# A change to a kernel

A Trainium2 kernel in Tile. Each change is traced through the code before it is run; then its result is given, and at the end why.

## The kernel

This version passes the check below.

~~~python
from collections import namedtuple
from contextlib import ExitStack
from math import ceil, sqrt
import concourse.bass as bass
import concourse.tile as tile
from concourse import mybir
from concourse._compat import with_exitstack
F32 = mybir.dt.float32
BF16 = mybir.dt.bfloat16
I32 = mybir.dt.int32
U8 = mybir.dt.uint8
AF = mybir.ActivationFunctionType
OP = mybir.AluOpType
AX = mybir.AxisListType
PSUM = bass.MemoryType.PSUM
DRAM = bass.MemoryType.DRAM
DVE = mybir.EngineType.DVE
SP = mybir.EngineType.SP
Part = namedtuple("Part", "tensor others")
P = 128
D = 64
HE = 256
GE = 2 * HE
W = 42
DW = D + W
PIECES = 3
NB = 512
K = 4
AHEAD = 14
LOADS = 5
SPREADS = 5
PREPARE = 5
BEHIND = 5
CLOSE = 12
BLOCK_STEPS = ((2, 3, 4, 4, 6, 7, 8, 9, 10, 14), (2, 3, 3, 4, 5, 6, 7, 8, 9, 10), (1, 2, 1, 2, 3))
ROWS = (0, 9)
READ = 8
ROWS_FROM = -1
READY = (5, 7)
LANDED = 4
COLUMNS = 8
COLUMNS_FROM = 8
XH_PARTS = 4
CUTOFF = 5.0
EPS = 1e-5
LN2 = 0.6931471805599453
BIG = 30.0
def node_blocks(N):
    first = N % NB
    assert N > NB and first % 2 == 0 and first <= HE
    sizes = ([first] if first else []) + [NB] * (N // NB)
    return [(sum(sizes[:i]), n) for i, n in enumerate(sizes)]
def block_steps(N, NG):
    steps = []
    for at, n in node_blocks(N):
        share = sqrt(min(1.0, (at + n) / N))
        spread = sqrt(share * (1.0 - share) / (NG * GE))
        steps.append(ceil(NG * (share + SPREADS * spread)))
    return steps
def slots_by_rows(NG):
    slots = []
    for queue in range(2):
        if not ROWS[queue]:
            continue
        n = 0
        for g in range(READY[queue], NG - 2):
            if (g - READY[queue] - ROWS_FROM + 1) * ROWS[queue] >= (n + 1) * P:
                slots.append((queue, g, K - 1 - queue))
                n += 1
    return slots
def slots_by_columns(NG):
    slots = []
    for g in range(NG - 2):
        if (g - 3 - COLUMNS_FROM + 1) * COLUMNS >= (len(slots) + 1) * P:
            slots.append((g, 1))
    return slots
def column_columns(NG):
    return -(-len(slots_by_columns(NG)) // COLUMNS) * COLUMNS
def row_columns(NG):
    queues = [queue for queue, _, _ in slots_by_rows(NG)]
    return [-(-queues.count(queue) // READ) * READ for queue in range(2)]
@with_exitstack
def gnn_resnorm_kernel(ctx: ExitStack, tc: tile.TileContext, a: dict, out: bass.AP, E: int):
    nc = tc.nc
    x = a["x"]
    N = x.shape[0]
    NG = a["eT"].shape[1]
    NR = a["dst_h"].shape[1]
    NH = 2 * NG
    NCH = a["xT"].shape[1]
    NBL = -(-N // NB)
    WIDE = max(NBL * NB, N - 1 + W)
    assert NCH * P >= N - 1 + W and NR * P >= NH and 8 * D * N < 2**24
    REST = LOADS + 2
    rows_base = nc.sbuf_base + -nc.sbuf_base % 32
    nc.alloc_sbuf_tensor("rows", [P, 4 * P], F32)
    const = ctx.enter_context(tc.tile_pool(name="const", bufs=1))
    dram = ctx.enter_context(tc.tile_pool(name="dram", bufs=1, space=DRAM))
    loads = ctx.enter_context(tc.tile_pool(name="loads", bufs=LOADS + 2))
    work = ctx.enter_context(tc.tile_pool(name="work", bufs=2))
    psum = ctx.enter_context(tc.tile_pool(name="psum", bufs=2, space=PSUM))
    def z_tile():
        return psum.tile([P, 2, NB], F32, name="z")
    def gh_tile():
        return psum.tile([P, NB], F32, name="gh")
    def tx_tile():
        return psum.tile([P, NB], F32, name="tx")
    low_d = dram.tile([NR, P], F32, name="low_d")
    row_d = dram.tile([PIECES, 4 * D], BF16, name="row_d")
    table = dram.tile([P * NCH, 2 * D], F32, name="table")
    src_i = const.tile([P, NG, K], I32, name="src_i")
    rel = const.tile([P, NG, K], F32, name="rel")
    cut = const.tile([P, NG, K], F32, name="cut")
    base_i = const.tile([33, NR * P], I32, name="base_i")
    far_i = const.tile([1, 1], I32, name="far_i")
    sums = const.tile([P, WIDE], F32, name="sums")
    sizes = {"ident": P, "least": NR, "wnb": 2 * D, "iota": K * W, "we1": 2 * D, "we2": 2 * D, "wn2": D,
             "ws1": 4 * D, "ws2": 2 * D, "bs1": 1}
    consts = const.tile([P, sum(sizes.values())], F32, name="consts")
    packed, at = {}, 0
    for name, n in sizes.items():
        packed[name] = consts[:, at : at + n]
        at += n
    FIRST = P + NR + 2 * D
    ident, least, wn2 = packed["ident"], packed["least"], packed["wn2"]
    wnb = packed["wnb"][: D + 1, :]
    iota = packed["iota"].rearrange("p (k w) -> p k w", k=K)
    we1, we2, ws2 = (packed[name].rearrange("p (h d) -> p h d", h=2) for name in ("we1", "we2", "ws2"))
    ws1 = packed["ws1"].rearrange("p (q o d) -> p q o d", q=2, o=2)
    one = const.tile([P, 1], F32, name="one")
    half = const.tile([P, 1], F32, name="half")
    eps = const.tile([P, 1], F32, name="eps")
    ones3 = const.tile([PIECES, HE], BF16, name="ones3")
    be3 = const.tile([PIECES, 2, D], BF16, name="be3")
    row3 = const.tile([PIECES, 2, K, D], BF16, name="row3")
    rs3 = const.tile([PIECES, K, D], BF16, name="rs3")
    half_n = a["xh"].shape[1]
    by_columns = {slot: n for n, slot in enumerate(slots_by_columns(NG))}
    columns_i = const.tile([P, column_columns(NG)], I32, name="columns_i")
    sides_i = const.tile([P, len(by_columns) * P], I32, name="sides_i")
    sides = sides_i.bitcast(F32)
    sign = const.tile([P, 1], F32, name="sign")
    border = const.tile([P, 1], F32, name="border")
    wn1_twice = const.tile([P, 2 * D], F32, name="wn1_twice")
    wns = const.tile([DW, REST, 2, 2 * D], F32, name="wns")
    xgs, xrs, eTs = {}, {}, {}
    made = {}
    def note(key, ins):
        made.setdefault(key, []).append(ins)
        return ins
    def behind(ins, *keys):
        for key in keys:
            for other in made.get(key, []):
                tc.add_manual_dep(ins.ins, other.ins.name,
                                  mybir.DependencyInfo(mybir.DependencyClass.Sync, mybir.DependencyReason.DATA),
                                  reason="one place of a step takes its waits")
    slots = slots_by_rows(NG)
    by_rows = {(g, k): n for n, (_, g, k) in enumerate(slots)}
    columns_of = row_columns(NG)
    rows_i = const.tile([P, sum(columns_of)], I32, name="rows_i")
    queues = (nc.sync, nc.scalar)
    firsts = (0, len([1 for queue, _, _ in slots if queue == 0]), len(slots))
    landed = [[tc.alloc_semaphore(f"rows{queue}_{i}") for i in range(LANDED)] for queue in range(2)]
    x_bytes = x.rearrange("(o n) d -> o (n d)", o=1).bitcast(U8)
    table_bytes = table.rearrange("(o n) d -> o (n d)", o=1).bitcast(U8)
    def arrived(g, k):
        n = by_rows[g, k]
        queue = slots[n][0]
        n -= firsts[queue]
        return landed[queue][n % LANDED], 16 * P * (n // LANDED + 1)
    def padding(g, k):
        return g * GE + k % 2 * HE + k // 2 * P >= E
    def gather(g):
        xg = loads.tile([P, K, P], F32, name="xg", bufs=AHEAD + BEHIND)
        xgs[g] = xg
        for k in range(K):
            if (g, k) in by_rows:
                continue
            if padding(g, k) or (g, k) in by_columns:
                nc.vector.memset(xg[:, k, :D], 0.0)
                continue
            note(("gather", g), nc.gpsimd.indirect_dma_start(
                out=xg[:, k, :D], out_offset=None, in_=x,
                in_offset=bass.IndirectOffsetOnAxis(ap=src_i[:, g, k : k + 1], axis=0)))
    def rows_left(queue):
        return (firsts[queue + 1] - firsts[queue]) * P - fetched[queue]
    def read_rows(i, queue, count):
        count = min(count, rows_left(queue))
        while i >= ROWS_FROM and len(row_at[queue]) < count:
            q, p = divmod(fetched[queue] + len(row_at[queue]), READ * P)
            assert p % READ == 0
            at = queue * columns_of[0] + q * READ
            row_at[queue] += nc.values_load_multi_w_load_instructions(
                rows_i[p // READ : p // READ + 1, at : at + READ], engines=[queues[queue].engine], min_val=0,
                max_val=4 * D * (N - 1), skip_runtime_bounds_check_because="src holds rows of x")[1]
    def fetch(i, queue, count):
        for _ in range(min(count, rows_left(queue)) if i >= ROWS_FROM else 0):
            n, r = divmod(fetched[queue], P)
            n += firsts[queue]
            _, g, k = slots[n]
            if r == 0:
                row_tiles[n, "in"], xrs[g, k] = row_tile(queue, n), row_tile(queue, n)
            ins = queues[queue].dma_start(row_tiles[n, "in"][r : r + 1, :D].bitcast(U8),
                                          x_bytes[:, bass.ds(row_at[queue].pop(0), 4 * D)])
            tc.no_tile_sem_insts.add(ins.ins.name)
            ins.then_inc(arrived(g, k)[0], 16)
            if r == 0:
                behind(ins, ("rows read", n - 2))
            fetched[queue] += 1
    row_at, row_tiles, fetched = [[], []], {}, [0, 0]
    def row_tile(queue, n):
        return nc.alloc_sbuf_tensor_at(f"xr{queue}_{n % 2}", [P, P], F32,
                                       offset=rows_base + (2 * queue + n % 2) * 4 * P).ap()
    bases = {}
    def load(g):
        old = ("scatter", g - LOADS - 4)
        if g % 2 == 0:
            n = min(2, NG - g)
            both = loads.tile([P, 2, HE], F32, name="eT", bufs=4)
            behind(note(("load", g), nc.sync.dma_start(both[:, :n], a["eT"][:, g : g + n, :])), old)
            for j in range(n):
                eTs[g + j] = both[:, j]
            _, at = nc.values_load_multi_w_load_instructions(
                base_i[32:33, 2 * g : 2 * g + 4], engines=[SP], min_val=0, max_val=8 * D * (N - 1),
                skip_runtime_bounds_check_because="they were clamped to these bounds")
            bases[g], bases[g + 1] = at[:2], at[2:]
        for h in range(2):
            behind(note(("load", g), nc.sync.dma_start(
                wns[D:DW, g % REST, h, :].bitcast(U8),
                table_bytes[:, bass.ds(bases[g][h], 8 * D * W)].rearrange("o (w f) -> (o w) f", w=W))), old)
    column_tiles, chosen_columns, columns_done = {}, {}, [0]
    def columns(i, pool):
        n = columns_done[0]
        if i < COLUMNS_FROM or n >= len(by_columns) * P:
            return
        p, q = (n // COLUMNS) % P, n // (COLUMNS * P) * COLUMNS
        _, at = nc.values_load_multi_w_load_instructions(
            columns_i[p : p + 1, q : q + COLUMNS], engines=[DVE], min_val=0, max_val=half_n - 1,
            skip_runtime_bounds_check_because="src holds rows of x")
        slot = list(by_columns)[n // P]
        if n % P == 0:
            column_tiles[slot] = pool.tile([P, P], F32, name="column", bufs=1)
        for j in range(COLUMNS):
            nc.vector.tensor_copy(column_tiles[slot][:, n % P + j : n % P + j + 1], xh[:, bass.ds(at[j], 1)])
        columns_done[0] += COLUMNS
        if columns_done[0] % P == 0:
            chosen_columns[slot] = pool.tile([P, P], F32, name="chosen", bufs=1)
            nc.vector.scalar_tensor_tensor(chosen_columns[slot], sides[:, n // P * P : (n // P + 1) * P], border,
                                           column_tiles[slot], OP.is_ge, OP.mult)
    xTs, zs, us, ss, ghs, hs, msgs, scs = ({} for _ in range(8))
    def onehot(g):
        last = nc.vector.tensor_tensor(xgs[g][:, :, D:DW], iota, rel[:, g, :].to_broadcast([P, K, W]), OP.is_equal)
        for k in range(K):
            if (g, k) in by_rows:
                last = nc.vector.tensor_copy(xrs[g, k][:, D:DW], xgs[g][:, k, D:DW])
                behind(last, ("rows read", by_rows[g, k] - 2))
        note(("onehot", g), last)
    def transposes(g, *needs):
        tx = tx_tile()[:DW].rearrange("f (k e) -> f k e", k=K)
        for k in range(K):
            if (g, k) in by_rows:
                ins = nc.tensor.transpose(tx[:, k, :], xrs[g, k][:, :DW], ident)
                note(("rows read", by_rows[g, k]), ins.wait_op(*arrived(g, k), "sem-ge"))
            else:
                ins = nc.tensor.transpose(tx[:, k, :], xgs[g][:, k, :DW], ident)
            if k == 0:
                behind(ins, *needs)
        xTs[g] = tx
    def xcopy(g):
        xT = work.tile([DW, K, P], F32, name="xT", bufs=3)
        note(("xcopy", g), nc.scalar.copy(xT, xTs[g]))
        xTs[g] = xT.rearrange("f (t h) e -> f h t e", h=2)
    def layer1_bias(g, *needs):
        zs[g] = z_tile()
        first = nc.tensor.matmul(zs[g][:, 0, :HE], be3.rearrange("q h d -> q (h d)"), ones3, start=True, stop=False,
                                 skip_group_check=True)
        behind(first, *needs)
    def layer1_edge(g):
        nc.tensor.matmul(zs[g][:, 0, :HE], we1.rearrange("a h d -> a (h d)"), eTs[g], start=False, stop=True,
                         skip_group_check=True)
    def layer1_node(g):
        for h in range(2):
            zn = zs[g][:, h, HE * (1 - h) : HE * (2 - h)]
            chosen = [t for t in range(2) if (g, 2 * t + h) in by_columns]
            nc.tensor.matmul(zn, wns[:, g % REST, h, :], xTs[g][:, h], start=True, stop=not chosen,
                             skip_group_check=True)
            for t in chosen:
                nc.tensor.matmul(zn[:, t * P : (t + 1) * P], wn1_twice, chosen_columns[g, 2 * t + h], start=False,
                                 stop=True, skip_group_check=True)
    def z_of(g):
        return zs[g].rearrange("p b e -> p (b e)")[:, : 3 * HE]
    every, edge, node = slice(0, 3 * HE), slice(0, HE), slice(HE, 3 * HE)
    def exps(g, part=every):
        if part.start == 0:
            us[g] = work.tile([P, 3 * HE], F32, name="u")
        nc.scalar.activation(us[g][:, part], z_of(g)[:, part], AF.Exp)
    def logs(g, part=every):
        nc.scalar.activation(us[g][:, part], us[g][:, part], AF.Ln, bias=one)
    def softplus(g, part=every):
        if part.start == 0:
            ss[g] = work.tile([P, 3, 2, P], F32, name="s", bufs=3)
        nc.vector.scalar_tensor_tensor(ss[g].rearrange("p i t e -> p (i t e)")[:, part], us[g][:, part], BIG,
                                       z_of(g)[:, part], OP.min, OP.max)
    def layer2_bias(g):
        gh = gh_tile()
        nc.tensor.matmul(gh, ones3[:, :P], row3.rearrange("q i k d -> q (i k d)"), start=True, stop=False,
                         skip_group_check=True)
        ghs[g] = gh.rearrange("p (i k d) -> p i k d", i=2, k=K)
    def layer2_edge(g):
        v = ghs[g].rearrange("p i (t h) d -> p i t h d", t=2)
        for t in range(2):
            nc.tensor.matmul(v[:, 0, t], ss[g][:, 0, t, :], we2, start=False, stop=False, skip_group_check=True)
    def layer2_node(g):
        for h in range(2):
            for t in range(2):
                nc.tensor.matmul(ghs[g][:, 1, 2 * t + h, :], ss[g][:, 1 + h, t, :], wn2, start=False,
                                 stop=h == 1 and t == 1, skip_group_check=True)
    def layer2(g):
        layer2_edge(g)
        layer2_node(g)
    def hcut(g):
        hs[g] = work.tile([P, K, D], F32, name="h")
        nc.vector.tensor_mul(hs[g], ghs[g][:, 1], cut[:, g, :].to_broadcast([P, K, D]))
    def message(g):
        msgs[g] = work.tile([P, K, D], F32, name="msg", bufs=3)
        nc.vector.tensor_mul(msgs[g], ghs[g][:, 0], hs[g])
    def scatter(g, sc):
        for t in range(2):
            ins = nc.tensor.matmul(sc, msgs[g][:, 2 * t : 2 * t + 2, :].rearrange("p h f -> p (h f)"),
                                   xgs[g][:, 2 * t : 2 * t + 2, D:DW], start=t == 0, stop=t == 1, skip_group_check=True)
        note(("scatter", g), ins)
        scs[g] = sc
    window_at = {}
    def window_bases(g):
        _, window_at[g] = nc.values_load_multi_w_load_instructions(
            base_i[0:1, 2 * g : 2 * g + 2], engines=[DVE], min_val=0, max_val=N - 1,
            skip_runtime_bounds_check_because="they were clamped to these bounds")
    def window(g):
        if g not in window_at:
            window_bases(g)
        for h in range(2):
            part = sums[h * D : (h + 1) * D, bass.ds(window_at[g][h], W)]
            nc.vector.tensor_add(part, part, scs[g][h * D : (h + 1) * D, h * W : (h + 1) * W])
    def node_block(first, n, pool):
        nq = -(-n // HE)
        p = min(P, n // 2)
        t = {}
        rows = slice(first, first + n)
        def tile3(name):
            return pool.tile([P, 2, 2, D], F32, name=name, bufs=3)[:p, :nq]
        def small(name):
            return pool.tile([P, 2, 2], F32, name=name, bufs=2)[:p, :nq]
        def hidden(z):
            t["z"] = z[:, :HE]
            for q in range(nq):
                nc.tensor.matmul(t["z"], ws1[:, q].rearrange("f o d -> f (o d)"),
                                 sums[:, first + q * HE : first + (q + 1) * HE], start=q == 0, stop=q == nq - 1,
                                 skip_group_check=True)
        def fetch():
            t["y"] = tile3("y")
            nc.sync.dma_start(t["y"], x[rows, :].rearrange("(q p k) d -> p q k d", q=nq, k=2))
        def center():
            mean = small("mean")
            nc.vector.tensor_reduce(mean, t["y"], AX.X, OP.add)
            nc.vector.scalar_tensor_tensor(t["y"], mean.to_broadcast([p, nq, 2, D]), -1.0 / D, t["y"], OP.mult, OP.add)
        def clamp():
            t["l"], t["zb"] = (pool.tile([P, HE], F32, name=name, bufs=2) for name in ("l_s", "zb"))
            nc.vector.tensor_scalar(t["l"], t["z"], packed["bs1"], BIG, OP.add, OP.min)
            nc.vector.tensor_scalar(t["zb"], t["z"], packed["bs1"], None, OP.add)
        def logs():
            nc.scalar.activation(t["l"], t["l"], AF.Exp)
            nc.scalar.activation(t["l"], t["l"], AF.Ln, bias=half, scale=0.5)
        def ssp():
            nc.vector.scalar_tensor_tensor(t["l"], t["zb"], -LN2, t["l"], OP.add, OP.max)
        def layer2(z):
            slots = t["l"].rearrange("f (p k) -> f k p", k=2)
            t["u"] = z[:p, :HE].rearrange("p (q k d) -> p q k d", q=2, k=2)
            nc.tensor.matmul(z[:p, :HE], ones3[:, :p], rs3.rearrange("q k d -> q (k d)"), start=True,
                             stop=False, skip_group_check=True)
            for k in range(2):
                nc.tensor.matmul(t["u"][:, :, k, :], slots[:, k, :p], ws2, start=False, stop=k == 1,
                                 skip_group_check=True)
        def add():
            nc.vector.scalar_tensor_tensor(t["y"], t["y"], 2.0, t["u"][:, :nq], OP.mult, OP.add)
        def square():
            t["y2"] = tile3("y2")
            nc.scalar.activation(t["y2"], t["y"], AF.Square)
        def variance():
            t["v"] = small("var")
            nc.vector.tensor_reduce(t["v"], t["y2"], AX.X, OP.add)
        def root():
            t["r"] = small("rstd")
            nc.scalar.activation(t["r"], t["v"], AF.Ln, bias=eps[:p], scale=1.0 / D)
            nc.scalar.activation(t["r"], t["r"], AF.Exp, scale=-0.5)
        def scale():
            v, r = small("scaled"), t["r"]
            nc.vector.tensor_scalar(v, t["v"], 1.0 / D, EPS, OP.mult, OP.add)
            nc.vector.tensor_mul(v, v, r)
            nc.vector.scalar_tensor_tensor(v, v, -0.5, r, OP.mult, OP.mult)
            nc.vector.scalar_tensor_tensor(r, v, 1.5, r, OP.add, OP.mult)
            nc.vector.tensor_mul(t["y"], t["y"], r.to_broadcast([p, nq, 2, D]))
        def store():
            nc.sync.dma_start(out[rows, :].rearrange("(q p k) d -> p q k d", q=nq, k=2), t["y"])
        return [Part(None, fetch), Part(hidden, clamp), Part(None, logs), Part(None, center), Part(None, ssp),
                Part(layer2, add), Part(None, square), Part(None, variance), Part(None, root), Part(None, scale),
                Part(None, store)]
    def node_part(part):
        if part.tensor:
            part.tensor(gh_tile())
        part.others()
    with tc.manual_schedule():
        cols = a["src_l"].rearrange("p (g k) -> p g k", k=K)
        nc.sync.dma_start(src_i[:, :AHEAD, :], cols[:, :AHEAD, :])
        nc.sync.dma_start(src_i[:, AHEAD:, :], cols[:, AHEAD:, :])
        with tc.tile_pool(name="prep", bufs=1) as prep:
            dst_h = prep.tile([P, NR, HE], I32, name="dst_h")
            nc.sync.dma_start(dst_h, a["dst_h"])
            nc.scalar.dma_start(consts[:, :FIRST], a["consts"][:, :FIRST])
            PARTS = 7
            assert NCH % (2 * PARTS) == 0 and K < NCH // (2 * PARTS) <= 2 * K and NCH * P <= WIDE
            CP = NCH // PARTS
            xT = sums[: D + 1, : NCH * P].rearrange("d (c p) -> d c p", p=P)
            def load_x(i):
                nc.sync.dma_start(xT[:, i * CP : (i + 1) * CP, :], a["xT"][:, i * CP : (i + 1) * CP, :])
            for i in range(3):
                load_x(i)
            nc.sync.dma_start(rows_i, a["rows"])
            nc.sync.dma_start(columns_i, a["columns"])
            nc.sync.dma_start(sides_i, a["sides"].partition_broadcast(P))
            dist = cut.rearrange("p g k -> p (g k)")
            nc.sync.dma_start(dist, a["dist_l"])
            dst_i = rel.bitcast(I32)
            nc.sync.dma_start(dst_i.rearrange("p g k -> p (g k)"), a["dst_l"])
            for g in range(AHEAD):
                gather(g)
            nc.vector.memset(one, 1.0)
            nc.vector.memset(half, 0.5)
            nc.vector.memset(eps, EPS)
            nc.vector.memset(ones3, 1.0)
            nln2 = prep.tile([P, 1], F32, name="nln2")
            nc.vector.memset(nln2, -LN2)
            steep = prep.tile([P, 1], F32, name="steep")
            nc.vector.memset(steep, 5.0 * (CUTOFF - 1.5))
            brow = prep.tile([1, 4, D], F32, name="brow")
            nc.scalar.dma_start(brow.rearrange("o i d -> o (i d)"), a["biases"])
            nc.scalar.dma_start(consts[:, FIRST:], a["consts"][:, FIRST:])
            nc.scalar.dma_start(wns[:D].rearrange("f r h o -> f (r h) o"),
                                a["Wn1"][:D, :].rearrange("f (r o) -> f r o", r=1).to_broadcast([D, 2 * REST, 2 * D]))
            for h in range(2):
                nc.scalar.dma_start(wn1_twice[h * D : (h + 1) * D, :], a["Wn1"][:D, :])
                nc.vector.memset(sign[h * D : (h + 1) * D], 2.0 * h - 1.0)
                nc.vector.memset(border[h * D : (h + 1) * D], float(half_n if h else 1 - half_n))
            dst_f = dst_h.bitcast(F32)
            nc.vector.tensor_copy(dst_f, dst_h)
            low = prep.tile([P, NR], F32, name="low")
            nc.vector.tensor_reduce(low, dst_f, AX.X, OP.min)
            nc.vector.tensor_scalar(low, low, 0.0, float(N - 1), OP.max, OP.min)
            ps = gh_tile()
            nc.tensor.transpose(ps[:NR, :P], low, ident)
            lowT = prep.tile([NR, P], F32, name="lowT")
            nc.vector.tensor_copy(lowT, ps[:NR, :P])
            nc.scalar.dma_start(low_d, lowT)
            base_b = prep.tile([P, NR * P], F32, name="base_b")
            nc.scalar.dma_start(base_b, low_d.rearrange("r p -> (r p)").partition_broadcast(P))
            high = prep.tile([P, NR], F32, name="high")
            nc.vector.tensor_reduce(high, dst_f, AX.X, OP.max)
            nc.vector.tensor_sub(high, high, low)
            nc.vector.tensor_scalar(high, high, float(1 - W), None, OP.add)
            early = prep.tile([P, NR], F32, name="early")
            nc.vector.tensor_sub(early, least, low)
            nc.vector.tensor_max(high, high, early)
            span = prep.tile([P, 1], F32, name="span")
            nc.vector.tensor_reduce(span, high, AX.X, OP.max)
            ps = gh_tile()
            nc.tensor.transpose(ps[:1, :P], span, ident)
            far = prep.tile([1, 1], F32, name="far")
            nc.vector.tensor_reduce(far, ps[:1, :P], AX.X, OP.max)
            nc.vector.tensor_scalar(far_i, far, 0.0, None, OP.is_gt)
            ps = gh_tile()
            for i, w in enumerate((we2[:D, 0, :], wn2)):
                n = w.shape[0]
                nc.tensor.matmul(ps[:1, i * D : (i + 1) * D], nln2[:n], w, start=True, stop=True)
            nc.vector.tensor_add(brow[:, 1:3, :], brow[:, 1:3, :], ps[:1, : 2 * D].rearrange("o (i d) -> o i d", d=D))
            mean = prep.tile([P, 3], F32, name="mean_w")
            nc.vector.tensor_reduce(mean[:, :2], ws2, AX.X, OP.add)
            nc.vector.tensor_reduce(mean[:1, 2:], brow[:, 3, :], AX.X, OP.add)
            nc.vector.scalar_tensor_tensor(ws2, mean[:, :2].to_broadcast([P, 2, D]), -1.0 / D, ws2, OP.mult, OP.add)
            nc.vector.scalar_tensor_tensor(brow[:, 3, :], mean[:1, 2:].to_broadcast([1, D]), -1.0 / D, brow[:, 3, :],
                                           OP.mult, OP.add)
            pieces = prep.tile([1, PIECES, 4 * D], BF16, name="pieces")
            rest = brow.rearrange("o i d -> o (i d)")
            for q in range(PIECES):
                nc.vector.tensor_copy(pieces[:, q, :], rest)
                if q < PIECES - 1:
                    nc.vector.tensor_sub(rest, rest, pieces[:, q, :])
            nc.scalar.dma_start(row_d.rearrange("(o q) f -> o q f", o=1), pieces)
            rows = prep.tile([PIECES, 4, D], BF16, name="rows")
            nc.scalar.dma_start(rows.rearrange("q i d -> q (i d)"), row_d)
            for i in range(3, PARTS):
                load_x(i)
            by_node = table.rearrange("(p c) f -> p c f", c=NCH)
            for i in range(PARTS):
                for c in range(i * CP, (i + 1) * CP, CP // 2):
                    m = CP // 2
                    ps = z_tile().rearrange("p b (k f) -> p (b k) f", k=K)
                    for k in range(m):
                        nc.tensor.matmul(ps[:, k, :], xT[:, c + k, :], wnb, start=True, stop=True)
                    tb = prep.tile([P, m, 2 * D], F32, name="tb", bufs=6)
                    nc.scalar.copy(tb[:, :K, :], ps[:, :K, :])
                    nc.vector.tensor_copy(tb[:, K:, :], ps[:, K:m, :])
                    nc.sync.dma_start(by_node[:, c : c + m], tb)
                    nc.vector.memset(sums[:, c * P : WIDE if c + m == NCH else (c + m) * P], 0.0)
                if i == 1:
                    nc.vector.tensor_copy(base_i[:1], base_b[:1])
                    nc.vector.tensor_scalar(base_i[32:33], base_b[32:33], float(8 * D), None, OP.mult)
                    nc.vector.tensor_scalar(rows_i, rows_i, float(4 * D), None, OP.mult)
                    upper = prep.tile([P, column_columns(NG)], F32, name="upper")
                    nc.vector.tensor_scalar(upper, columns_i, float(half_n), float(-half_n), OP.is_ge, OP.mult)
                    nc.vector.tensor_tensor(columns_i, columns_i, upper, OP.add)
                    nc.vector.tensor_scalar(sides, sides_i, sign, None, OP.mult)
                    for k in range(2):
                        nc.vector.tensor_copy(be3[:, k, :], rows[:, 0, :])
                    for k in range(K):
                        nc.vector.tensor_copy(row3[:, :, k, :], rows[:, 1:3, :])
                        nc.vector.tensor_copy(rs3[:, k, :], rows[:, 3, :])
                if i == 2:
                    nc.scalar.activation(dist, dist, AF.Sigmoid, bias=steep, scale=-5.0)
                    nc.scalar.preload_act_table_set("natural_log_exp_and_others")
                    nc.vector.tensor_copy(rel, dst_i)
                    for t in range(2):
                        r = rel[:, :, 2 * t : 2 * t + 2]
                        nc.vector.tensor_sub(r, r, base_b[:, :NH].rearrange("p (g h) -> p g h", h=2))
        with tc.tile_pool(name="finish", bufs=1) as finish:
            xh = finish.tile([P, half_n], F32, name="xh")
            blocks = list(zip(node_blocks(N), block_steps(N, NG)))
            last = NG - 1
            parts, begun, complete, rest = {}, None, 0, []
            def at(f, g, *more):
                if 0 <= g < NG:
                    f(g, *more)
            def behind_by(i):
                close = last - CLOSE
                return [g for g in ([i - 2] if i <= close else []) + ([i - 1] if i >= close else []) if g >= 0]
            for g in range(LOADS - 1):
                load(g)
            for g in range(2):
                onehot(g)
            for i in range(-1, last - 1):
                now = parts.pop(i, [])
                early = [part for part in now if part.tensor]
                at(load, i + LOADS)
                if 0 <= i < XH_PARTS:
                    part = slice(half_n * i // XH_PARTS, half_n * (i + 1) // XH_PARTS)
                    nc.sync.dma_start(xh[:, part], a["xh"][:, part])
                if i >= 0:
                    at(gather, i + AHEAD)
                transposes(i + 1, ("load", i + 1), ("gather", i + 1), ("onehot", i + 1))
                xcopy(i + 1)
                read_rows(i, 1, ROWS[1])
                fetch(i, 1, ROWS[1] - 6)
                layer1_bias(i + 1)
                at(layer2_bias, i)
                for n, g in enumerate(behind_by(i)):
                    scatter(g, zs[i + 1][:, 1, HE + 2 * n * W : HE + 2 * (n + 1) * W])
                layer1_edge(i + 1)
                layer1_node(i + 1)
                exps(i + 1)
                fetch(i, 1, 3)
                logs(i + 1)
                fetch(i, 1, 3)
                for g in behind_by(i):
                    window(g)
                at(layer2, i)
                for part in early:
                    part.tensor(tx_tile())
                at(hcut, i)
                at(message, i)
                softplus(i + 1)
                for part in early:
                    part.others()
                at(onehot, i + 3)
                columns(i, finish)
                for part in now:
                    if not part.tensor:
                        part.others()
                complete = i
                if blocks and complete >= blocks[0][1] - PREPARE and not begun:
                    begun = node_block(*blocks[0][0], finish)
                    begun.pop(0).others()
                if blocks and complete >= blocks[0][1]:
                    steps = next(steps for steps in BLOCK_STEPS if i + steps[-1] < last - 1)
                    for n, part in zip(steps, begun):
                        parts.setdefault(i + n, []).append(part)
                    rest = begun[len(steps) :]
                    blocks.pop(0)
                    begun = None
            assert len(blocks) == 1 and begun and not parts
            begun.pop(2).others()
            transposes(last, ("load", last), ("gather", last), ("onehot", last))
            xcopy(last)
            layer1_bias(last)
            layer2_bias(last - 1)
            scatter(last - 2, zs[last][:, 1, HE : HE + 2 * W])
            layer1_edge(last)
            layer1_node(last)
            for some in (edge, node):
                exps(last, some)
                logs(last, some)
            square, variance, root, scale, store = (part.others for part in rest)
            square()
            window(last - 2)
            for g in range(last - 1, last + 1):
                window_bases(g)
            layer2(last - 1)
            layer2_bias(last)
            softplus(last, edge)
            layer2_edge(last)
            softplus(last, node)
            layer2_node(last)
            hcut(last - 1)
            message(last - 1)
            scatter(last - 1, tx_tile()[:, : 2 * W])
            variance()
            root()
            hcut(last)
            message(last)
            scatter(last, tx_tile()[:, : 2 * W])
            window(last - 1)
            window(last)
            hidden, clamp = begun.pop(0)
            hidden(gh_tile())
            scale()
            clamp()
            store()
            for part in begun:
                node_part(part)
    far = nc.values_load(far_i[0:1, 0:1], min_val=0, max_val=1,
                         skip_runtime_bounds_check_because="a comparison's result")
    with tc.If(far > 0), tc.tile_pool(name="outside", bufs=1) as o:
        iota_n = o.tile([P, NB], F32, name="iota_n")
        nc.gpsimd.iota(iota_n, pattern=[[1, NB]], base=0, channel_multiplier=0,
                       allow_small_or_imprecise_dtypes=True)
        wn1 = o.tile([P, 2 * D], F32, name="wn1")
        nc.sync.dma_start(wn1, a["Wn1"])
        bnc = o.tile([P, 1], F32, name="bnc")
        nc.sync.dma_start(bnc, a["bn1"].rearrange("(f o) -> f o", o=1))
        with tc.For_i(0, NG, 1) as g:
            index = [o.tile([P, K], I32, name=f"index{i}") for i in range(2)]
            nc.vector.tensor_copy(index[0], src_i[:, bass.ds(g, 1), :].rearrange("p o k -> p (o k)"))
            nc.sync.dma_start(index[1], a["dst_l"][:, bass.ds(g * K, K)])
            away = o.tile([P, K], F32, name="away")
            nc.vector.tensor_scalar(away, rel[:, bass.ds(g, 1), :].rearrange("p o k -> p (o k)"), float(W), None,
                                    OP.is_ge)
            cutg = o.tile([P, K], F32, name="cutg")
            nc.vector.tensor_copy(cutg, cut[:, bass.ds(g, 1), :].rearrange("p o k -> p (o k)"))
            nc.vector.tensor_mul(away, away, cutg)
            to = o.tile([P, K], F32, name="to")
            nc.vector.tensor_copy(to, index[1])
            e = o.tile([P, HE], F32, name="e")
            nc.sync.dma_start(e, a["eT"][:, bass.ds(g, 1), :].rearrange("p o e -> p (o e)"))
            xg = o.tile([P, K, 2, D], F32, name="xg2")
            for k in range(K):
                for i in range(2):
                    nc.gpsimd.indirect_dma_start(
                        out=xg[:, k, i, :], out_offset=None, in_=x,
                        in_offset=bass.IndirectOffsetOnAxis(ap=index[i][:, k : k + 1], axis=0))
            z = z_tile()
            for k in range(K):
                nc.tensor.transpose(z[:, 0, k * P : (k + 1) * P], xg[:, k].rearrange("p i d -> p (i d)"), ident)
            xT = o.tile([P, NB], F32, name="xT2")
            nc.vector.tensor_copy(xT, z[:, 0, :])
            z = z_tile()
            nc.tensor.matmul(z[:, 1, :HE], be3.rearrange("q h d -> q (h d)"), ones3, start=True, stop=False,
                             skip_group_check=True)
            nc.tensor.matmul(z[:, 1, :HE], we1.rearrange("a h d -> a (h d)"), e, start=False, stop=True,
                             skip_group_check=True)
            nc.tensor.matmul(z[:, 0, :], wn1, xT, start=True, stop=True)
            zf = o.tile([P, 3 * HE], F32, name="zf")
            nc.vector.tensor_scalar(zf[:, :NB], z[:, 0, :], bnc, None, OP.add)
            nc.vector.tensor_copy(zf[:, NB:], z[:, 1, :HE])
            s = o.tile([P, 3 * HE], F32, name="s2")
            nc.scalar.activation(s, zf, AF.Exp)
            nc.scalar.activation(s, s, AF.Ln, bias=one)
            nc.vector.scalar_tensor_tensor(s, s, BIG, zf, OP.min, OP.max)
            gh = gh_tile()
            v = gh.rearrange("p (i k d) -> p i k d", i=2, k=K)
            nc.tensor.matmul(gh, ones3[:, :P], row3.rearrange("q i k d -> q (i k d)"), start=True, stop=False,
                             skip_group_check=True)
            for t in range(2):
                nc.tensor.matmul(v[:, 0, 2 * t : 2 * t + 2, :], s[:, NB + t * P : NB + (t + 1) * P], we2,
                                 start=False, stop=False, skip_group_check=True)
            for k in range(K):
                nc.tensor.matmul(v[:, 1, k, :], s[:, k * P : (k + 1) * P], wn2, start=False, stop=k == K - 1,
                                 skip_group_check=True)
            h = o.tile([P, K, D], F32, name="h2")
            nc.vector.tensor_mul(h, v[:, 1], away.to_broadcast([P, K, D]))
            msg = o.tile([P, K, D], F32, name="msg2")
            nc.vector.tensor_mul(msg, v[:, 0], h)
            for b in range(NBL):
                oh = o.tile([P, K, NB], F32, name="oh2")
                ps = gh_tile()
                for k in range(K):
                    nc.vector.tensor_scalar(oh[:, k, :], iota_n, to[:, k : k + 1], None, OP.is_equal)
                    nc.tensor.matmul(ps[:D], msg[:, k, :], oh[:, k, :], start=k == 0, stop=k == K - 1)
                part = sums[:D, b * NB : (b + 1) * NB]
                nc.vector.tensor_add(part, part, ps[:D])
                nc.vector.tensor_scalar(to, to, float(-NB), None, OP.add)
        for block in node_blocks(N):
            for part in node_block(*block, o):
                node_part(part)
def layouts(inputs):
    import numpy as np
    x = np.asarray(inputs["x"])
    src, dst = (np.asarray(inputs[n]) for n in ("src", "dst"))
    dist = np.asarray(inputs["edge_weight1"])[:, 0]
    edge = np.asarray(inputs["edge_attr_64"])
    N, E = x.shape[0], src.shape[0]
    NG = -(-E // GE)
    NR = -(-2 * NG // P)
    NCH = -(-(N - 1 + W) // P)
    def padded(v, n, fill):
        return np.concatenate([v, np.full((n - v.shape[0],) + v.shape[1:], fill, v.dtype)])
    def lanes(v, fill):
        v = padded(v, NG * GE, fill).reshape(NG, 2, 2, P)
        return np.ascontiguousarray(v.transpose(3, 0, 2, 1).reshape(P, NG * K))
    out = {"x": np.ascontiguousarray(x)}
    out["src_l"] = lanes(src, 0)
    rows = []
    for queue, columns in enumerate(row_columns(NG)):
        chosen = [out["src_l"].reshape(P, NG, K)[:, g, k] for q, g, k in slots_by_rows(NG) if q == queue]
        if not chosen:
            continue
        v = padded(np.concatenate(chosen), P * columns, 0).reshape(-1, P, READ)
        rows.append(v.transpose(1, 0, 2).reshape(P, columns))
    out["rows"] = np.ascontiguousarray(np.concatenate(rows, axis=1))
    chosen = np.concatenate([out["src_l"].reshape(P, NG, K)[:, g, k] for g, k in slots_by_columns(NG)])
    out["sides"] = np.ascontiguousarray(chosen)
    v = padded(chosen, P * column_columns(NG), 0).reshape(-1, P, COLUMNS)
    out["columns"] = np.ascontiguousarray(v.transpose(1, 0, 2).reshape(P, -1))
    half_n = -(-N // 2)
    out["xh"] = np.ascontiguousarray(np.concatenate([x[:half_n].T, padded(x[half_n:], half_n, 0.0).T]))
    out["dst_l"] = lanes(dst, dst[-1])
    out["dist_l"] = lanes(dist, 1e6)
    out["dst_h"] = np.ascontiguousarray(padded(dst, NR * P * HE, dst[-1]).reshape(NR, P, HE).transpose(1, 0, 2))
    e = padded(edge, NG * GE, 0.0).reshape(NG, 2, HE, D)
    out["eT"] = np.ascontiguousarray(e.transpose(1, 3, 0, 2).reshape(2 * D, NG, HE))
    t = padded(x, NCH * P, 0.0).reshape(P, NCH, D).transpose(2, 1, 0)
    out["xT"] = np.ascontiguousarray(np.concatenate([t, np.ones_like(t[:1])]))
    steps = block_steps(N, NG)
    least = np.zeros(NR * P, np.float32)
    for (at, n), step in zip(node_blocks(N), steps):
        least[2 * step : 2 * NG] = at + n
    w = {n: np.asarray(inputs[f"L0_gnn_{n}"]) for n in ("We1", "We2", "Ws1", "Ws2", "Wn1", "Wn2")}
    b = {n: np.asarray(inputs[f"L0_gnn_{n}"]) for n in ("be1", "be2", "bn1", "bn2", "bs1", "bs2")}
    def twice(v):
        t = np.zeros((2, v.shape[0], 2, v.shape[1]), np.float32)
        t[0, :, 0], t[1, :, 1] = v, v
        return t.reshape(2 * v.shape[0], 2 * v.shape[1])
    lower = np.zeros((P, 2 * D), np.float32)
    lower[:D], lower[D] = w["Wn1"][D:], b["bn1"]
    sides = np.zeros((2, D, 2, 2, D), np.float32)
    sides[:, :, 0, 0], sides[:, :, 1, 1] = w["Ws1"], w["Ws1"]
    out["consts"] = np.concatenate([
        np.eye(P, dtype=np.float32), least.reshape(NR, P).T, lower,
        np.tile(np.arange(W, dtype=np.float32), (P, K)), twice(w["We1"]), twice(w["We2"]), w["Wn2"],
        sides.reshape(P, 4 * D), twice(w["Ws2"]), np.tile(b["bs1"], 2)[:, None]], axis=1)
    out["biases"] = np.concatenate([b[n] for n in ("be1", "be2", "bn2", "bs2")])[None]
    out["Wn1"], out["bn1"] = np.ascontiguousarray(w["Wn1"]), b["bn1"]
    return out
def kernel(**inputs):
    import concourse.bacc as bacc
    from concourse.bass_utils import run_bass_kernel_spmd
    nc = bacc.Bacc("TRN2", target_bir_lowering=False, num_devices=1)
    arrays, args = {}, {}
    for name, v in layouts(inputs).items():
        arrays[f"in_{name}"] = v
        args[name] = nc.dram_tensor(f"in_{name}", v.shape, mybir.dt.from_np(v.dtype), kind="ExternalInput").ap()
    out = nc.dram_tensor("out", inputs["x"].shape, F32, kind="ExternalOutput").ap()
    with tile.TileContext(nc) as tc:
        gnn_resnorm_kernel(tc, args, out, inputs["src"].shape[0])
    r = run_bass_kernel_spmd(nc, [arrays], core_ids=[0])
    return r.results[0]["out"]
~~~

## The check

Each version is built for the chip and then run in the instruction-level simulator with its race detector on. The run must end, and the outputs must be finite and agree with the reference within bounds. A version can fail by a data race, a semaphore race, a deadlock, NaN or inf, wrong values, a read of memory that it has not written, or a refusal by the build. The simulator fills memory that was never written with NaN and refuses most reads of bytes that still belong to an earlier tile. Tile gives a tile its slot at its first write; tiles of one tag take their slots in the order in which the code first writes them, while other ready work may be reordered; a deadlock over slots is found when the kernel is built.

## Change 1, to the kernel above

~~~diff
--- before.py
+++ after.py
@@ -9,6 +9,7 @@
 BF16 = mybir.dt.bfloat16
 I32 = mybir.dt.int32
 U8 = mybir.dt.uint8
+U16 = mybir.dt.uint16
 AF = mybir.ActivationFunctionType
 OP = mybir.AluOpType
 AX = mybir.AxisListType
@@ -31,6 +32,7 @@
 SPREADS = 5
 PREPARE = 5
 BEHIND = 5
+TABLE_BUFS = 6
 CLOSE = 12
 BLOCK_STEPS = ((2, 3, 4, 4, 6, 7, 8, 9, 10, 14), (2, 3, 3, 4, 5, 6, 7, 8, 9, 10), (1, 2, 1, 2, 3))
 ROWS = (0, 9)
@@ -38,7 +40,8 @@
 ROWS_FROM = -1
 READY = (5, 7)
 LANDED = 4
-COLUMNS = 8
+COLUMNS = 24
+BASES = 4
 COLUMNS_FROM = 8
 XH_PARTS = 4
 CUTOFF = 5.0
@@ -92,12 +95,19 @@
     WIDE = max(NBL * NB, N - 1 + W)
     assert NCH * P >= N - 1 + W and NR * P >= NH and 8 * D * N < 2**24
     REST = LOADS + 2
-    rows_base = nc.sbuf_base + -nc.sbuf_base % 32
-    nc.alloc_sbuf_tensor("rows", [P, 4 * P], F32)
-    const = ctx.enter_context(tc.tile_pool(name="const", bufs=1))
+    nc.alloc_sbuf_tensor("rows", [P, 4 * P], F32, side="right")
+    rows_base = nc.sbuf_top
+    assert rows_base % 32 == 0
+    half_n = a["xh"].shape[1]
+    xh_at = nc.sbuf_base + -nc.sbuf_base % 32
+    nc.alloc_sbuf_tensor("arena", [P, half_n], F32)
+    xh = nc.alloc_sbuf_tensor_at("xh", [P, 4 * half_n], U8, offset=xh_at).ap()
+    assert xh_at + 4 * half_n < 2**16
+    const = ctx.enter_context(tc.tile_pool(name="const", bufs=1, side="right"))
     dram = ctx.enter_context(tc.tile_pool(name="dram", bufs=1, space=DRAM))
-    loads = ctx.enter_context(tc.tile_pool(name="loads", bufs=LOADS + 2))
-    work = ctx.enter_context(tc.tile_pool(name="work", bufs=2))
+    inner = ctx.enter_context(ExitStack())
+    loads = inner.enter_context(tc.tile_pool(name="loads", bufs=LOADS + 2, side="right"))
+    work = inner.enter_context(tc.tile_pool(name="work", bufs=2, side="right"))
     psum = ctx.enter_context(tc.tile_pool(name="psum", bufs=2, space=PSUM))
     def z_tile():
         return psum.tile([P, 2, NB], F32, name="z")
@@ -134,13 +144,9 @@
     be3 = const.tile([PIECES, 2, D], BF16, name="be3")
     row3 = const.tile([PIECES, 2, K, D], BF16, name="row3")
     rs3 = const.tile([PIECES, K, D], BF16, name="rs3")
-    half_n = a["xh"].shape[1]
     by_columns = {slot: n for n, slot in enumerate(slots_by_columns(NG))}
-    columns_i = const.tile([P, column_columns(NG)], I32, name="columns_i")
-    sides_i = const.tile([P, len(by_columns) * P], I32, name="sides_i")
-    sides = sides_i.bitcast(F32)
-    sign = const.tile([P, 1], F32, name="sign")
-    border = const.tile([P, 1], F32, name="border")
+    columns_at = const.tile([P, column_columns(NG)], U16, name="columns_at")
+    window_i = const.tile([1, NR * P], U16, name="window_i")
     wn1_twice = const.tile([P, 2 * D], F32, name="wn1_twice")
     wns = const.tile([DW, REST, 2, 2 * D], F32, name="wns")
     xgs, xrs, eTs = {}, {}, {}
@@ -228,25 +234,34 @@
             behind(note(("load", g), nc.sync.dma_start(
                 wns[D:DW, g % REST, h, :].bitcast(U8),
                 table_bytes[:, bass.ds(bases[g][h], 8 * D * W)].rearrange("o (w f) -> (o w) f", w=W))), old)
-    column_tiles, chosen_columns, columns_done = {}, {}, [0]
+    column_tiles, chosen_columns, side_tiles, columns_done = {}, {}, {}, [0]
     def columns(i, pool):
         n = columns_done[0]
-        if i < COLUMNS_FROM or n >= len(by_columns) * P:
+        left = len(by_columns) * P - n
+        if i < COLUMNS_FROM or left <= 0:
             return
         p, q = (n // COLUMNS) % P, n // (COLUMNS * P) * COLUMNS
+        count = min(COLUMNS, left)
         _, at = nc.values_load_multi_w_load_instructions(
-            columns_i[p : p + 1, q : q + COLUMNS], engines=[DVE], min_val=0, max_val=half_n - 1,
+            columns_at[p : p + 1, q : q + COLUMNS], engines=[DVE], min_val=xh_at, max_val=xh_at + 4 * (half_n - 1),
             skip_runtime_bounds_check_because="src holds rows of x")
-        slot = list(by_columns)[n // P]
-        if n % P == 0:
-            column_tiles[slot] = pool.tile([P, P], F32, name="column", bufs=1)
-        for j in range(COLUMNS):
-            nc.vector.tensor_copy(column_tiles[slot][:, n % P + j : n % P + j + 1], xh[:, bass.ds(at[j], 1)])
-        columns_done[0] += COLUMNS
-        if columns_done[0] % P == 0:
-            chosen_columns[slot] = pool.tile([P, P], F32, name="chosen", bufs=1)
-            nc.vector.scalar_tensor_tensor(chosen_columns[slot], sides[:, n // P * P : (n // P + 1) * P], border,
-                                           column_tiles[slot], OP.is_ge, OP.mult)
+        for j in range(count):
+            m, r = divmod(n + j, P)
+            slot = list(by_columns)[m]
+            if r == 0:
+                column_tiles[slot] = pool.tile([P, P], F32, name="column", bufs=2)
+                side_tiles[slot] = pool.tile([P, P], I32, name="side", bufs=2)
+                nc.sync.dma_start(side_tiles[slot], a["sides"][m : m + 1, :].rearrange("o p -> (o p)")
+                                  .partition_broadcast(P))
+            nc.vector.tensor_copy(column_tiles[slot].bitcast(U8)[:, 4 * r : 4 * r + 4],
+                                  xh[:, bass.ds(at[j] - xh_at, 4)])
+            if r == P - 1:
+                chosen_columns[slot] = pool.tile([P, P], F32, name="chosen", bufs=2)
+                for h, op in enumerate((OP.is_lt, OP.is_ge)):
+                    rows = slice(h * D, (h + 1) * D)
+                    nc.vector.scalar_tensor_tensor(chosen_columns[slot][rows], side_tiles[slot][rows], float(half_n),
+                                                   column_tiles[slot][rows], op, OP.mult)
+        columns_done[0] += count
     xTs, zs, us, ss, ghs, hs, msgs, scs = ({} for _ in range(8))
     def onehot(g):
         last = nc.vector.tensor_tensor(xgs[g][:, :, D:DW], iota, rel[:, g, :].to_broadcast([P, K, W]), OP.is_equal)
@@ -332,9 +347,12 @@
         scs[g] = sc
     window_at = {}
     def window_bases(g):
-        _, window_at[g] = nc.values_load_multi_w_load_instructions(
-            base_i[0:1, 2 * g : 2 * g + 2], engines=[DVE], min_val=0, max_val=N - 1,
+        g -= g % BASES
+        _, at = nc.values_load_multi_w_load_instructions(
+            window_i[0:1, 2 * g : 2 * (g + BASES)], engines=[DVE], min_val=0, max_val=N - 1,
             skip_runtime_bounds_check_because="they were clamped to these bounds")
+        for j in range(BASES):
+            window_at[g + j] = at[2 * j : 2 * j + 2]
     def window(g):
         if g not in window_at:
             window_bases(g)
@@ -425,8 +443,8 @@
             for i in range(3):
                 load_x(i)
             nc.sync.dma_start(rows_i, a["rows"])
+            columns_i = prep.tile([P, column_columns(NG)], I32, name="columns_i")
             nc.sync.dma_start(columns_i, a["columns"])
-            nc.sync.dma_start(sides_i, a["sides"].partition_broadcast(P))
             dist = cut.rearrange("p g k -> p (g k)")
             nc.sync.dma_start(dist, a["dist_l"])
             dst_i = rel.bitcast(I32)
@@ -448,8 +466,6 @@
                                 a["Wn1"][:D, :].rearrange("f (r o) -> f r o", r=1).to_broadcast([D, 2 * REST, 2 * D]))
             for h in range(2):
                 nc.scalar.dma_start(wn1_twice[h * D : (h + 1) * D, :], a["Wn1"][:D, :])
-                nc.vector.memset(sign[h * D : (h + 1) * D], 2.0 * h - 1.0)
-                nc.vector.memset(border[h * D : (h + 1) * D], float(half_n if h else 1 - half_n))
             dst_f = dst_h.bitcast(F32)
             nc.vector.tensor_copy(dst_f, dst_h)
             low = prep.tile([P, NR], F32, name="low")
@@ -499,25 +515,28 @@
             for i in range(3, PARTS):
                 load_x(i)
             by_node = table.rearrange("(p c) f -> p c f", c=NCH)
+            pieces_made = 0
             for i in range(PARTS):
                 for c in range(i * CP, (i + 1) * CP, CP // 2):
                     m = CP // 2
                     ps = z_tile().rearrange("p b (k f) -> p (b k) f", k=K)
                     for k in range(m):
                         nc.tensor.matmul(ps[:, k, :], xT[:, c + k, :], wnb, start=True, stop=True)
-                    tb = prep.tile([P, m, 2 * D], F32, name="tb", bufs=6)
+                    tb = nc.alloc_sbuf_tensor_at(f"tb{pieces_made}", [P, m, 2 * D], F32,
+                                                 offset=xh_at + pieces_made % TABLE_BUFS * 8 * D * m).ap()
+                    pieces_made += 1
                     nc.scalar.copy(tb[:, :K, :], ps[:, :K, :])
                     nc.vector.tensor_copy(tb[:, K:, :], ps[:, K:m, :])
                     nc.sync.dma_start(by_node[:, c : c + m], tb)
                     nc.vector.memset(sums[:, c * P : WIDE if c + m == NCH else (c + m) * P], 0.0)
                 if i == 1:
-                    nc.vector.tensor_copy(base_i[:1], base_b[:1])
+                    nc.vector.tensor_copy(window_i, base_b[:1])
                     nc.vector.tensor_scalar(base_i[32:33], base_b[32:33], float(8 * D), None, OP.mult)
                     nc.vector.tensor_scalar(rows_i, rows_i, float(4 * D), None, OP.mult)
                     upper = prep.tile([P, column_columns(NG)], F32, name="upper")
                     nc.vector.tensor_scalar(upper, columns_i, float(half_n), float(-half_n), OP.is_ge, OP.mult)
                     nc.vector.tensor_tensor(columns_i, columns_i, upper, OP.add)
-                    nc.vector.tensor_scalar(sides, sides_i, sign, None, OP.mult)
+                    nc.vector.tensor_scalar(columns_at, columns_i, 4.0, float(xh_at), OP.mult, OP.add)
                     for k in range(2):
                         nc.vector.tensor_copy(be3[:, k, :], rows[:, 0, :])
                     for k in range(K):
@@ -531,7 +550,6 @@
                         r = rel[:, :, 2 * t : 2 * t + 2]
                         nc.vector.tensor_sub(r, r, base_b[:, :NH].rearrange("p (g h) -> p g h", h=2))
         with tc.tile_pool(name="finish", bufs=1) as finish:
-            xh = finish.tile([P, half_n], F32, name="xh")
             blocks = list(zip(node_blocks(N), block_steps(N, NG)))
             last = NG - 1
             parts, begun, complete, rest = {}, None, 0, []
@@ -551,7 +569,7 @@
                 at(load, i + LOADS)
                 if 0 <= i < XH_PARTS:
                     part = slice(half_n * i // XH_PARTS, half_n * (i + 1) // XH_PARTS)
-                    nc.sync.dma_start(xh[:, part], a["xh"][:, part])
+                    nc.sync.dma_start(xh.bitcast(F32)[:, part], a["xh"][:, part])
                 if i >= 0:
                     at(gather, i + AHEAD)
                 transposes(i + 1, ("load", i + 1), ("gather", i + 1), ("onehot", i + 1))
@@ -610,7 +628,8 @@
             square()
             window(last - 2)
             for g in range(last - 1, last + 1):
-                window_bases(g)
+                if g not in window_at:
+                    window_bases(g)
             layer2(last - 1)
             layer2_bias(last)
             softplus(last, edge)
@@ -634,6 +653,7 @@
             store()
             for part in begun:
                 node_part(part)
+    inner.close()
     far = nc.values_load(far_i[0:1, 0:1], min_val=0, max_val=1,
                          skip_runtime_bounds_check_because="a comparison's result")
     with tc.If(far > 0), tc.tile_pool(name="outside", bufs=1) as o:
@@ -734,7 +754,7 @@
         rows.append(v.transpose(1, 0, 2).reshape(P, columns))
     out["rows"] = np.ascontiguousarray(np.concatenate(rows, axis=1))
     chosen = np.concatenate([out["src_l"].reshape(P, NG, K)[:, g, k] for g, k in slots_by_columns(NG)])
-    out["sides"] = np.ascontiguousarray(chosen)
+    out["sides"] = np.ascontiguousarray(chosen.reshape(-1, P))
     v = padded(chosen, P * column_columns(NG), 0).reshape(-1, P, COLUMNS)
     out["columns"] = np.ascontiguousarray(v.transpose(1, 0, 2).reshape(P, -1))
     half_n = -(-N // 2)
~~~

### Trace

1. The diff in order.
- `U16` dtype, `TABLE_BUFS = 6`, `COLUMNS` 8 to 24, `BASES = 4`.
- `rows` moves to the right side, with `rows_base = nc.sbuf_top`; a left `arena` of `4 * half_n` bytes per partition is reserved; `xh` is a raw U8 tensor at `xh_at`; the const, loads and work pools go right.
- `columns_i`, `sides_i`, `sign` and `border` leave const; `columns_at` and `window_i` (U16) enter.
- `columns()` takes up to 24 columns per step, fetches `side` tiles, and uses two half compares.
- `window_bases` loads four steps at once.
- `columns_i` becomes a prep tile; the `sign` and `border` memsets go.
- `tb` leaves the prep pool tag (`bufs=6`) and becomes `nc.alloc_sbuf_tensor_at(f"tb{pieces_made}", ...)`.
- `window_i` and `columns_at` are written at `i == 1`.
- `xh` is loaded through a bitcast; the last `window_bases` is guarded; `inner.close()` is added; `sides` becomes 2-D.

2. Rows and arena. `rows` reserves 4*128*4 = 2048 bytes and `row_tile` uses offsets `(2 * queue + n % 2) * 4 * P`, thus 0, 512, 1024, 1536. Taking `nc.sbuf_top` after the allocation gives the lower edge of a right-side block, with the 32-byte alignment asserted. The four regions stay inside it. The space moves rather than grows: `sides_i` leaves, `tb` leaves prep, and `xh` leaves finish.

3. Column indices. Could a U16 value overflow? `assert xh_at + 4 * half_n < 2**16` bounds it, and the fp32 multiply and add of integers below 2^16 are exact. The address is `xh_at + 4*c`, and the use subtracts `xh_at` and takes 4 bytes, so column c is read as bytes 4c to 4c+3. The destination, `bitcast(U8)[:, 4r : 4r + 4]`, is column r.

4. Column loop by hand. The first trip, i = 8, has n = 0, p = 0, q = 0 and fills columns 0 to 23. At i = 13, n = 120: j = 0 to 7 fill r = 120 to 127 of slot 0, then j = 8 begins slot 1 with its own tile and side DMA. In the layout, `reshape(-1, P, COLUMNS)` then `transpose(1, 0, 2)` puts index n at partition `(n // 24) % 128`, column `n // 3072 * 24`, matching `p, q`. On the last trip `count = min(24, left)` stops at the end. `slots_by_columns` admits slot m at g with `(g - 10) * 24 >= (m + 1) * 128`: m = 0 gives g = 16. Slot 0 is finished at i = 13, and `layer1_node(16)` is issued at i = 15. The timing holds.

5. Chosen values. Is the half selection preserved? Partitions 0 to 63 use `is_lt half_n` and 64 to 127 use `is_ge half_n`, each multiplied by the column. The int32 `side` operand is converted exactly below 2^24 (the Trainium skill's "VectorE: DVE Perf Modes" gives fp32 compute). Both SBUF inputs of each half start in the same quadrant. The `side`, `column` and `chosen` tiles are pool tiles with two slots, so their reuse is ordered by Tile.

6. Window bases. For g = 5, `g -= g % BASES` gives 4 and loads columns 8 to 15 of `window_i`, setting `window_at[4..7]`. At the end `2 * (g + 4)` can pass 2*NG, but NR*P is a multiple of 8 and the whole row is written by `tensor_copy(window_i, base_b[:1])`. The scalar base at partition 32 is still written, and `base_i[:1]` has no reader left. The guard at the tail avoids a second load only. This closes.

7. The table pieces. `PARTS` is 7 with two pieces each, so 14 pieces run. The offset is `xh_at + pieces_made % TABLE_BUFS * 8 * D * m`. Pieces 0, 6 and 12 have one offset; 1, 7 and 13 the next. For m = 6 a slot is 3072 bytes and six take 18432; N between 8919 and 10711 would suit that m, so `4 * half_n` is at least 17840, which varies with N and cannot be settled here, as N is not printed.

8. Who orders piece 6 behind piece 0? Piece 0 does `nc.scalar.copy(tb[:, :K, :], ...)`, the vector copy, then `nc.sync.dma_start(by_node[:, c : c + m], tb)`. Piece 6 does a scalar copy into the same bytes under the handle `tb6`. Earlier, the pool tag `tb` with `bufs=6` made the seventh tile wait for the release of the first, which depends on its DMA. That wait went with the pool tile.

9. Does Tile follow raw tensors by address? The kernel's own rows are the evidence: `row_tiles[n, "in"], xrs[g, k] = row_tile(queue, n), row_tile(queue, n)` creates two handles over one place so that DMA writes and transposes are not linked, `wait_op(*arrived(g, k), "sem-ge")` supplies the order, and `behind(ins, ("rows read", n - 2))` is added by hand when another handle reuses the bytes. Two handles would be pointless under address tracking. No `note` or `behind` exists for `tb`.

10. Can other waits supply the order by accident? The scalar copy of piece 6 waits for the PE matmuls of piece 6. Those need a `z` slot, freed by the copies of piece 4, and `xT`, loaded by `load_x`, all seven of which are issued on SP before the first piece. None waits for the `tb0` store. The vector memset of `sums` waits for the PE reads and for the `load_x` DMAs that wrote those columns. The store itself reads `tb0` and writes `table`; the first reader of `table` is `load(0)`, after all pieces. The Trainium skill's "DMA: Bandwidth & Descriptors" puts a DMA's fixed cost near 2 µs and gives its semaphore as the only completion order. So scalar and vector writes of `tb6` are unordered with the DMA read of `tb0`.

11. `xh` over `tb`. Are the xh loads at i = 0 to 3 behind the stores? They come on SP after `load(0)`, whose DMA reads `table` and must wait for the stores to it on that same sequencer. That chain orders them although the handles differ.

12. Weighing. The index arithmetic, the windows and the pool moves close. The remaining fault is the reuse of `tb` bytes from piece 6 on, with no wait on the store of six pieces before. It rests on Tile tracking raw tensors by handle, which the rows code shows but does not prove. The forecast is a data race between a `tb` store and the copies of a later piece; if Tile does compare addresses, the version would pass.

Verdict before the run: it fails with a data race (chance of passing: 34 in 100).

### Result

The version passed the check. It also gave the right result on a Trainium2 chip.

## Why change 1 passed

A near version failed with a data race:

~~~text
RaceCondition: Single-core race (core 0)
WRITE(tb0_461) without proper synchronization with prior op READ(tb0_361) that updates DMAHW0_49 to 64, but this WRITE only waited on DMAHW0_49 >= 48. The prior op is SDMA packets on HWDGE queue of SP (qSPDynamicHW) engines 0,1,2,3,4,5,6,7,8,9,10,11,12,13,14,15 (#14 on engine 0).
Prior Instruction I-364 :  SP DMACopy wait:S[DVE_49]>=29 out=[dt.float32@table_72_set:[[12544, 128], [1, 896]]] in=[dt.float32@tb0_361_set:[[896, 128], [1, 896]]] queue=qSPDynamicHW mode=Copy oob_is_err=True cce_op=AluOpType.bypass single_packet=False ant_dge_precooked=True  update:S[DMAHW0_49]+=16
[cut]
~~~

From that version to this one:

~~~diff
--- before.py
+++ after.py
@@ -523,5 +523,5 @@
                     for k in range(m):
                         nc.tensor.matmul(ps[:, k, :], xT[:, c + k, :], wnb, start=True, stop=True)
-                    tb = nc.alloc_sbuf_tensor_at(f"tb{pieces_made % TABLE_BUFS}", [P, m, 2 * D], F32,
+                    tb = nc.alloc_sbuf_tensor_at(f"tb{pieces_made}", [P, m, 2 * D], F32,
                                                  offset=xh_at + pieces_made % TABLE_BUFS * 8 * D * m).ap()
                     pieces_made += 1
~~~

The weakest place is the storage of `tb`. The old pool tag with `bufs=6` made piece 6 wait for piece 0's tile. Now each piece is a raw tensor at `offset=xh_at + pieces_made % TABLE_BUFS * 8 * D * m`, so piece 6 writes the bytes that piece 0's store on SP reads.

The line that keeps it right is `nc.alloc_sbuf_tensor_at(f"tb{pieces_made}", ...)`. Each of the 14 pieces has its own name, and the detector found the accesses ordered.

The near version differs only in that name. With `pieces_made % TABLE_BUFS`, a later write of `tb0` waited for `DMAHW0_49 >= 48`, while the store I-364 that reads the earlier `tb0` raises it to 64. The pair is likely pieces 0 and 6.

The rule inferred from the two runs is that overlapping raw tensors placed with `alloc_sbuf_tensor_at` are ordered when their names differ, and that reusing a name at its place loses the order. The builder's code is not printed. The Trainium skill's "DMA: Bandwidth & Descriptors" says why it matters: only the full completion count shows that a DMA has finished.

The arena fits: 896 elements mean m = 7, so six slots take 21504 bytes, under `4 * half_n` of at least 24752.

The trace in hindsight. Steps 9 and 10 went wrong. Step 9 asked "Does Tile follow raw tensors by address?" and answered from the row tiles. Those are named `f"xr{queue}_{n % 2}"`, so the same name returns, both for the two handles made together and for slot n + 2. By the inferred rule, that would be why `behind(ins, ("rows read", n - 2))` is needed. The `tb` names never repeat. The trace wrote down `tb6` beside `tb0` and did not test this difference, which was printed. Step 10's search for accidental waits then answered the wrong question. The forecast race is not in the passing version.

Step 7 is also off. For m = 6, `NCH` must be exactly 84, so N lies in 10584 to 10711, not from 8919. The fit could be settled: `4 * half_n` is at least 3584m - 336, against 3072m for six slots, with m at least 5. The actual m is 7, by the message.

To carry over. Where a pool tag is replaced by raw tensors that rotate over fixed offsets, compare their names as well as their bytes: here fresh names at one place came out ordered and a repeated name raced, so rows with a repeating name are no model for tensors with fresh ones.
